# A change to a kernel

A Trainium2 kernel in raw Bass. Each change is traced through the code before it is run; then its result is given, and at the end why.

## The inputs

The reference program's inputs, by name, type and shape:

~~~text
x: float32 [8, 128, 128, 128]
L0_conv_Wq: float32 [128, 128]
L0_conv_bq: float32 [128]
L0_conv_Wk: float32 [128, 128]
L0_conv_bk: float32 [128]
L0_conv_Wv: float32 [128, 128]
L0_conv_bv: float32 [128]
L0_conv_W1: float32 [256, 128]
L0_conv_b1: float32 [256]
L0_conv_W2: float32 [128, 256]
L0_conv_b2: float32 [128]
L1_conv_w_conv1_pw: float32 [128, 128, 1, 1]
L1_conv_b_conv1_pw: float32 [128]
L1_conv_w_conv1_dw: float32 [128, 1, 3, 3]
L1_conv_b_conv1_dw: float32 [128]
L1_conv_w_conv2_g: float32 [16, 8, 3, 3]
L1_conv_b_conv2_g: float32 [16]
L1_conv_w_conv2_pw: float32 [16, 8, 1, 1]
L1_conv_b_conv2_pw: float32 [16]
L1_conv_w_conv211: float32 [16, 128, 1, 1]
L1_conv_b_conv211: float32 [16]
L1_conv_attgamma: float32 [1, 16, 1, 1]
L1_conv_ga1: float32 [1, 128, 1, 1]
L1_conv_selfb: float32 [1, 16, 128]
L1_conv_selfw: float32 [1, 16, 2304]
~~~

## The kernel

This version passes the check below. Parts that the changes do not touch are left out, as marked.

~~~python
from contextlib import ExitStack
import concourse.bass as bass
from concourse import mybir
FP32 = mybir.dt.float32
FP32R = mybir.dt.float32r
ALU = mybir.AluOpType
ACT = mybir.ActivationFunctionType
AXIS_X = mybir.AxisListType.X
C = 128
H = W = 128
GS = 8
WIN = GS * GS
HID = 256
BANK = 512
TILES_PER_IMAGE = H // GS
PAIRS = W // GS // 2
HALF = W // 2
ROWS = 16
BANDS_PER_IMAGE = H // ROWS
PAD = 2
WP = W + 2
XROWS = ROWS + 4
EROWS = ROWS + 2
CHUNK_ROWS = BANK // W
CHUNKS = ROWS // CHUNK_ROWS
PW_CHUNKS = XROWS // CHUNK_ROWS
TAPS = 9
NSET = 16
Q = CHUNKS * TAPS
PRODUCTS = 12
TAP_BUFFERS = 4
HALVES = ((0, 10), (10, 18))
VECTOR_MERGES = tuple(TAPS * j + t for j in range(CHUNKS) for t in (0, 2)) + (4, 22)
POOL_MERGES = tuple(TAPS * j + 6 for j in range(CHUNKS))
OPS = [op for q in range(Q) for op in [("product", q)] + [("merge", q - 2)] * (q - 2 in VECTOR_MERGES)]
OP_COUNT = {op: i + 1 for i, op in enumerate(OPS)}
PARTNERS = {q + 1 for q in VECTOR_MERGES + POOL_MERGES}
TERMS = [q for q in range(Q) if q not in PARTNERS]
VECTOR_TERMS = [q for q in TERMS if q not in POOL_MERGES]
TERM_SLOT = {q: q + (7 if q in POOL_MERGES else 3 if q in VECTOR_MERGES else 1) for q in TERMS}
FIRST_TERM = [min((TERM_SLOT[q], q) for q in TERMS if q // TAPS == j)[1] for j in range(CHUNKS)]
LAST_TERM = [max((TERM_SLOT[q], q) for q in TERMS if q // TAPS == j)[1] for j in range(CHUNKS)]
TERM_COUNT = {q: i + 1 for i, q in enumerate(sorted(VECTOR_TERMS, key=lambda q: (TERM_SLOT[q], q)))}
BACK_SLOTS = [TERM_SLOT[LAST_TERM[j]] + 2 for j in range(CHUNKS)]
ATT_HIGH, ATT_LOW = 23.2, 25
CONV_SLOTS = 18
COEFFICIENT_SLOT = 21
PW_SLOTS = [25, 27, 29, 31, 33]
def at_least(engine, semaphore, value):
    if isinstance(value, int) and value <= 0:
        return
    engine.wait_ge(semaphore, value)
def pipelined(engine, steps, parts, step):
    def peeled(s):
        step([s - k if 0 <= s - k < steps else None for k in range(parts)], s % 2)
    for s in range(4):
        peeled(s)
    with engine.Fori(2, steps // 2) as i:
        for s in range(2):
            step([i * 2 + (s - k) for k in range(parts)], s)
    for s in range(steps, steps + parts - 1):
        peeled(s)
def window_pair(image_rows, pair):
    return image_rows[:, :, 2 * GS * pair:2 * GS * (pair + 1)].rearrange("c h (w v) -> c w h v", w=2)
def score_window(slot, half):
    group, odd = divmod(slot, 2)
    return 4 * group + ((3, 1) if odd else (0, 2))[half]
def windows(in_window_order):
    return in_window_order.rearrange("c w (h v) -> c w h v", v=GS)
def mix_tokens(nc, x, x2, Wq, bq, Wk, bk, Wv, bv, W1, b1, W2, b2):
# ... lines 71 to 73 left out
    with ExitStack() as ctx:
        def sb(name, shape, dt=FP32):
            return ctx.enter_context(nc.sbuf_tensor(name, shape, dt))
        def bank(name, banks=1):
            return ctx.enter_context(nc.psum_tensor(name, [C, banks * BANK], FP32))
        def sem(name):
            return ctx.enter_context(nc.semaphore(name))
        raw = sb("raw", [C, 7, C])
        wT = sb("wT", [C, 7, C])
        ident = sb("ident", [C, C])
        bias_q, bias_k, bias_v, bias_2 = (sb(f"bias_{n}", [C, 1]) for n in "qkv2")
        bias_1 = sb("bias_1", [C, 2])
# ... lines 86 to 100 left out
        xo = [sb(f"xo{p}", [C, GS, W]) for p in range(2)]
        ring = [bank(f"ring{p}") for p in range(2)]
        ps_s = bank("ps_s")
        ps_ta = bank("ps_ta", 2)
        ps_w2 = bank("ps_w2", 2)
        loaded = sem("loaded")
        ident_zero, ident_ready = sem("ident_zero"), sem("ident_ready")
# ... lines 108 to 110 left out
        x_in = [sem(f"x_in{p}") for p in range(2)]
# ... lines 112 to 117 left out
        def input_count(m, p):
            return (m - p) // 2 * 16 + 16 if isinstance(m, int) else (m - p) * 8 + 16
        def half(t, h):
            return t[:, :, HALF * h:HALF * (h + 1)]
        def x_tile(n):
            first = (n % TILES_PER_IMAGE) * GS
            return x[bass.ds(n // TILES_PER_IMAGE, 1), :, bass.ds(first, GS), :].rearrange("b c h w -> (b c) h w")
        def x2_tile(n):
            first = (n % TILES_PER_IMAGE) * GS + PAD
            return x2[bass.ds(n // TILES_PER_IMAGE, 1), :, bass.ds(first, GS), :].rearrange("b c h w -> (b c) h w")
        with nc.Block() as block:
            @block.sync
            def _(sp):
# ... lines 131 to 134 left out
                for m in range(2):
                    sp.dma_start(bias_1[:, m:m + 1], b1[m * C:(m + 1) * C].rearrange("(c a) -> c a", a=1)).then_inc(loaded, 16)
                sp.dma_start(xt[0][:, :, :], x_tile(0)).then_inc(x_in[0], 16)
                sp.dma_start(xt[1][:, :, :], x_tile(1)).then_inc(x_in[1], 16)
                sp.wait_ge(zeros_ready, 1)
                for r in (0, H + PAD):
                    sp.dma_start(x2[:, :, r:r + PAD, :].rearrange("b c h w -> c b (h w)"), zero_rows[:, :, :]).then_inc(zeros_stored, 16)
                def load_and_store(n, p, uses, more=True):
                    if more:
                        sp.wait_ge(x1_ready, 2 * n + 2)
                        sp.dma_start(xt[p][:, :, :], x_tile(n + 2)).then_inc(x_in[p], 16)
                    sp.wait_ge(xo_ready, 2 * n + 2)
                    sp.dma_start(x2_tile(n), xo[p][:, :, :]).then_inc(stored[p], 16)
# ... lines 148 to 156 left out
            def _(pool):
                nc.gpsimd.memset(ident[:, :], 0.0).then_inc(ident_zero, 1)
                pool.wait_ge(ident_zero, 1)
                nc.gpsimd.affine_select(out=ident[:, :], in_=ident[:, :], compare_op=ALU.not_equal, fill=1.0, base=0,
                                        pattern=[[-1, C]], channel_multiplier=1).then_inc(ident_ready, 1)
                nc.gpsimd.memset(zero_rows[:, :, :], 0.0).then_inc(zeros_ready, 1)
                nc.gpsimd.memset(probsT[:, :, :], 0.0).then_inc(zeros_ready, 1)
            @block.tensor
            def _(pe):
                pe.wait_ge(loaded, 16 * 13)
                pe.wait_ge(ident_ready, 1)
                for i in range(7):
                    if i >= 2:
                        pe.wait_ge(wt_ready, i - 1)
                    nc.tensor.matmul(ring[i % 2][:, 0:C], raw[:, i, :], ident[:, :], is_transpose=True,
                                     start=True, stop=True).then_inc(wt_done, 1)
                pe.wait_ge(wt_ready, 7)
                def project(m, p, which):
                    if which == 0:
                        at_least(pe, x_in[p], input_count(m, p))
                    for h in range(2):
                        if which == 0 and isinstance(m, int) and m == 1:
                            pe.wait_ge(qkv_ready, 5 + h)
                        elif which == 0:
                            at_least(pe, gelu_ready, 4 * m - 5 + h)
                        else:
                            pe.wait_ge(qkv_ready, 6 * m + 1 + h)
                        nc.tensor.matmul(ring[h][:, :], wT[:, which, :], half(xt[p], h), start=True, stop=True).then_inc(qkv_done, 1)
                def values(m, p):
                    pe.wait_ge(xw_ready, m + 1)
                    for h in range(2):
                        pe.wait_ge(qkv_ready, 6 * m + 3 + h)
                        for j in range(PAIRS // 2):
                            mm = nc.tensor.matmul(ring[h][:, C * j:C * (j + 1)], xw[:, PAIRS * h + 2 * j:PAIRS * h + 2 * j + 2, :], wT[:, 2, :],
                                                  start=(j == 0), stop=(j == PAIRS // 2 - 1), skip_group_check=True)
                        mm.then_inc(qkv_done, 1)
                def window_scores(m):
                    pe.wait_ge(qkv_ready, 6 * m + 4)
                    at_least(pe, centred, m)
                    for a in range(2):
                        for j in range(PAIRS):
                            w = score_window(j, a)
                            mm = nc.tensor.matmul(ps_s[WIN * a:WIN * (a + 1), WIN * j:WIN * (j + 1)],
                                                  q_sb[:, w, :], k_sb[:, w, :],
                                                  start=(j == 0), stop=(j == PAIRS - 1), skip_group_check=True)
                    mm.then_inc(s_done, 1)
                def transpose_probs(n):
                    pe.wait_ge(probs_ready, n + 1)
                    at_least(pe, x1_ready, 2 * n - 1)
                    for g in range(PAIRS // 2):
                        mm = nc.tensor.matmul(ps_ta[:, C * g:C * (g + 1)], probs[:, 2 * g:2 * g + 2, :], ident[:, :],
                                              is_transpose=True, start=True, stop=True)
                    mm.then_inc(t_done, 1)
                def attend(n, p):
                    pe.wait_ge(probsT_ready, n + 1)
                    pe.wait_ge(qkv_ready, 6 * n + 6)
                    for h in range(2):
                        out = ps_ta[:, BANK * h:BANK * (h + 1)].rearrange("c (h w) -> c h w", h=GS)
                        for j in range(PAIRS // 2):
                            pair = h * PAIRS // 2 + j
                            mm = nc.tensor.matmul(window_pair(out, j), vT[p][:, pair, :], probsT[:, pair, :],
                                                  start=(j == 0), stop=(j == PAIRS // 2 - 1), skip_group_check=True)
                        mm.then_inc(av_done, 1)
                def mlp_up(n, front):
                    pe.wait_ge(x1_ready, 2 * n + 2)
                    for h in range(2):
                        for m in range(2):
# ... lines 224 to 229 left out
                            nc.tensor.matmul(ring[m][:, :], wT[:, 3 + m, :], x1[:, 4 * h:4 * h + 4, :],
                                             start=True, stop=True).then_inc(w1_done, 1)
                def mlp_down(n):
                    for h in range(2):
                        pe.wait_ge(gelu_ready, 4 * n + 2 + 2 * h)
                        at_least(pe, xo_ready, 2 * n - 1 + h)
                        for m in range(2):
                            mm = nc.tensor.matmul(ps_w2[:, BANK * h:BANK * (h + 1)], wT[:, 5 + m, :], hidden[:, h, m, :],
                                                  start=(m == 0), stop=(m == 1))
                        mm.then_inc(w2_done, 1)
                def step(items, p):
                    m, n = items
                    if m is not None:
                        project(m, p, 0)
                        project(m, p, 1)
                    if n is not None:
                        transpose_probs(n)
                    if m is not None:
                        values(m, p)
                    if n is not None:
                        attend(n, 1 - p)
                    if m is not None:
                        window_scores(m)
                    if n is not None:
                        mlp_up(n, m is not None)
                        mlp_down(n)
                pipelined(pe, tiles, 2, step)
            @block.scalar
            def _(act):
                act.wait_ge(loaded, 16 * 13)
                act.wait_ge(zeros_ready, 2)
                def step(items, p):
                    m, n = items
                    if m is not None:
                        at_least(act, s_done, m)
                        for i, (dst, bias) in enumerate(((q_sb, bias_q), (k_sb, bias_k))):
                            for h in range(2):
                                act.wait_ge(qkv_done, 6 * m + 2 * i + h + 1)
                                nc.scalar.activation(windows(dst[:, PAIRS * h:PAIRS * (h + 1), :]),
                                                     ring[h][:, :].rearrange("c (h w v) -> c w h v", h=GS, v=GS),
                                                     ACT.Identity, bias=bias[:, 0:1]).then_inc(qkv_ready, 1)
                    if n is not None:
                        act.wait_ge(t_done, n + 1)
                        at_least(act, av_done, 2 * n)
                        low = ps_ta[WIN:C, 0:BANK].rearrange("l (g b k) -> l g b k", b=2, k=WIN)
                        nc.scalar.activation(probsT[0:WIN, :, 0:WIN], ps_ta[0:WIN, 0:BANK].rearrange("l (j k) -> l j k", k=WIN), ACT.Copy)
                        for b in range(2):
                            a = nc.scalar.activation(probsT[WIN:C, b:PAIRS:2, WIN:C], low[:, :, 1 - b, :], ACT.Copy)
                        a.then_inc(probsT_ready, 1)
                    if m is not None:
                        for h in range(2):
                            act.wait_ge(qkv_done, 6 * m + 5 + h)
                            nc.scalar.activation(vT[p][:, 4 * h:4 * h + 4, :], ring[h][:, :].rearrange("c (h w) -> c h w", h=4),
                                                 ACT.Copy).then_inc(qkv_ready, 1)
                    if n is not None:
                        at_least(act, w2_done, 2 * n)
                        for h in range(2):
                            for i in range(2):
                                act.wait_ge(w1_done, 4 * n + 2 * h + i + 1)
                                nc.scalar.activation(hidden[:, h, i, :], ring[i][:, :], ACT.Gelu,
                                                     bias=bias_1[:, i:i + 1]).then_inc(gelu_ready, 1)
                    if m is not None:
                        act.wait_ge(centred, m + 1)
                        at_least(act, probs_ready, m)
                        nc.scalar.activation(expd[:, :, :], scores[:, :, :], ACT.Exp, scale=scale).then_inc(exp_done, 1)
                pipelined(act, tiles, 2, step)
            @block.vector
            def _(dve):
# ... lines 298 to 300 left out
                def stores_done(n, p):
                    if isinstance(n, int):
                        at_least(dve, stored[p], (n - p) // 2 * 16)
                    else:
                        dve.wait_ge(stored[p], (n - p) * 8)
                def step(items, p):
                    m, n = items
                    if m is not None:
                        dve.wait_ge(x_in[p], input_count(m, p))
                        at_least(dve, qkv_done, 6 * m)
                        nc.vector.tensor_copy(windows(xw[:, :, :]), xt[p][:, :, :].rearrange("c h (w v) -> c w h v", v=GS)).then_inc(xw_ready, 1)
                    if n is not None:
                        at_least(dve, w1_done, 4 * n)
                        at_least(dve, xo_ready, 2 * n)
                        for h in range(2):
                            dve.wait_ge(av_done, 2 * n + h + 1)
                            nc.vector.scalar_tensor_tensor(
                                out=half(x1, h), in0=ps_ta[:, BANK * h:BANK * (h + 1)].rearrange("c (h w) -> c h w", h=GS),
                                scalar=bias_v[:, 0:1], in1=half(xt[1 - p], h), op0=ALU.add, op1=ALU.add).then_inc(x1_ready, 1)
                    if m is not None:
                        s = ps_s[:, :].rearrange("k (j l) -> k j l", l=WIN)
                        dve.wait_ge(s_done, m + 1)
                        nc.vector.reduce_max(row_max[:, :], s, AXIS_X).then_inc(maxed, 1)
                        dve.wait_ge(maxed, m + 1)
                        at_least(dve, exp_done, m)
                        nc.vector.tensor_tensor(scores[:, :, :], s, row_max[:, :].unsqueeze(2).to_broadcast([C, PAIRS, WIN]),
                                                ALU.subtract).then_inc(centred, 1)
                    if n is not None:
                        stores_done(n, 1 - p)
                        for h in range(2):
                            dve.wait_ge(w2_done, 2 * n + h + 1)
                            nc.vector.scalar_tensor_tensor(
                                out=xo[1 - p][:, 4 * h:4 * h + 4, :], in0=ps_w2[:, BANK * h:BANK * (h + 1)].rearrange("c (h w) -> c h w", w=W),
                                scalar=bias_2[:, 0:1], in1=x1[:, 4 * h:4 * h + 4, :], op0=ALU.add, op1=ALU.add).then_inc(xo_ready, 1)
                    if m is not None:
                        dve.wait_ge(exp_done, m + 1)
                        nc.vector.reduce_sum(row_sum[:, :], expd[:, :, :], AXIS_X).then_inc(summed, 1)
                        dve.wait_ge(summed, m + 1)
                        nc.vector.reciprocal(row_inv[:, :], row_sum[:, :]).then_inc(inverted, 1)
                        dve.wait_ge(inverted, m + 1)
                        at_least(dve, t_done, m)
                        nc.vector.tensor_tensor(probs[:, :, :], expd[:, :, :], row_inv[:, :].unsqueeze(2).to_broadcast([C, PAIRS, WIN]),
                                                ALU.mult).then_inc(probs_ready, 1)
                pipelined(dve, tiles, 2, step)
def convolve(nc, x2, out, w_pw, b_pw, w_dw, b_dw, w_g, b_g, w_att, b_att, w_211, b_211, gamma, ga1, selfb, selfw):
    images = out.shape[0]
    bands = images * BANDS_PER_IMAGE
    SLOTS = 2 * TAPS + 1
    with ExitStack() as ctx:
        ctx.enter_context(nc.allow_non_contiguous_dma(reason="small transposed weights"))
        def sb(name, shape, dt=FP32):
            return ctx.enter_context(nc.sbuf_tensor(name, shape, dt))
        def bank(name, banks=1):
            return ctx.enter_context(nc.psum_tensor(name, [C, banks * BANK], FP32))
        def sem(name):
            return ctx.enter_context(nc.semaphore(name))
        ident = sb("ident2", [C, C])
        pw_raw = sb("pw_raw", [C, C])
        pwT = sb("pwT", [C, C])
        bias_pw, bias_dw = sb("bias_pw", [C, 1]), sb("bias_dw", [C, 1])
        dw = sb("dw", [C, TAPS])
# ... lines 362 to 371 left out
        ga_row = sb("ga_row", [C, C])
        basis = sb("basis", [C, SLOTS, C], FP32R)
        flag_top, flag_bottom = sb("flag_top", [C, bands]), sb("flag_bottom", [C, bands])
        bias_top, bias_bottom = sb("bias_top", [C, bands]), sb("bias_bottom", [C, bands])
        xin = [sb(f"xin{p}", [C, XROWS, WP]) for p in range(2)]
        e0 = [sb(f"e0_{p}", [C, XROWS, WP]) for p in range(2)]
        enh = [sb(f"enh{p}", [C, 2, EROWS, WP]) for p in range(2)]
        enh_x = sb("enh_x", [C, ROWS, W])
        tap_sb = [sb(f"tap{i}", [C, HALVES[0][1], W]) for i in range(TAP_BUFFERS)]
        h_sb = sb("h_sb", [C, BANK])
        h_up = sb("h_up", [C, BANK])
        h_prod = sb("h_prod", [C, BANK])
        att_hi = sb("att_hi", [C, BANK], FP32R)
        att_lo = sb("att_lo", [C, BANK], FP32R)
        att = [sb(f"att{p}", [C, CHUNKS, BANK], FP32R) for p in range(2)]
        products = sb("products", [C, PRODUCTS, 2, BANK])
        summedT = [sb(f"summedT{i}", [C, BANK]) for i in range(2)]
        out_sb = sb("out_sb", [C, ROWS, W])
        ps_k = [bank(f"ps_k{i}", 2) for i in range(2)]
        ps_t = [bank(f"ps_t{i}") for i in range(2)]
        ps_f = bank("ps_f")
        ps_m = bank("ps_m")
        loaded, zeroed, ident_ready = sem("loaded2"), sem("zeroed"), sem("ident_ready2")
        mask_step, setup_step, pwT_done, basis_ready = sem("mask_step"), sem("setup_step"), sem("pwT_done"), sem("basis_ready")
        flags_ready = sem("flags_ready")
        x_in = [sem(f"band_in{p}") for p in range(2)]
        pw_done, e0_ready = sem("pw_done"), sem("e0_ready")
        conv_done, h_ready, moved, h_prod_ready = sem("conv_done"), sem("h_ready"), sem("moved"), sem("h_prod_ready")
        att_done, att_hi_ready, att_lo_ready = sem("att_done"), sem("att_hi_ready"), sem("att_lo_ready")
        att_in = [sem(f"att_in{p}") for p in range(2)]
        tap_ready, dw_done, enh_ready, enh_x_ready = sem("tap_ready"), sem("dw_done"), sem("enh_ready"), sem("enh_x_ready")
        swapped = [[sem(f"swapped{p}_{h}") for h in range(2)] for p in range(2)]
        k_done, product_ready, term_done = sem("k_done"), sem("product_ready"), sem("term_done")
        pool_merged, pool_term_done = sem("pool_merged"), sem("pool_term_done")
        sum_done, sumT_ready, back_done, out_ready = sem("sum_done"), sem("sumT_ready"), sem("back_done"), sem("out_ready")
        stored = [sem(f"chunk_stored{j}") for j in range(CHUNKS)]
        LOADS = 7 + CHUNKS * 5 + CHUNKS + 4 * 2
        ring_memory = products[:, :, :, :].rearrange("c a s n -> c (a s n)")
        sw_raw = ring_memory[:, 0:2 * TAPS * C]
        basis_full = ring_memory[:, 2 * TAPS * C:2 * TAPS * C + SLOTS * C].rearrange("c (s n) -> c s n", n=C)
        def rounds(n, p, each):
            return (n - p) // 2 * each if isinstance(n, int) else (n - p) * (each // 2)
        def x_band(n):
            return x2[bass.ds(n // BANDS_PER_IMAGE, 1), :, bass.ds((n % BANDS_PER_IMAGE) * ROWS, XROWS), :].rearrange("b c h w -> (b c) h w")
        def out_chunk(n, j):
            first = (n % BANDS_PER_IMAGE) * ROWS + CHUNK_ROWS * j
            return out[bass.ds(n // BANDS_PER_IMAGE, 1), :, bass.ds(first, CHUNK_ROWS), :].rearrange("b c h w -> (b c) h w")
        with nc.Block() as block:
            @block.sync
            def _(sp):
                sp.wait_ge(zeroed, 1)
                count = [0]
                def load(dst, src):
                    sp.dma_start(dst, src).then_inc(loaded, 16)
                    count[0] += 1
                def column(v):
                    return v.rearrange("(c a) -> c a", a=1)
# ... lines 429 to 448 left out
                def swap_channels(m, p, h):
                    sp.wait_ge(enh_ready, 2 * m + h + 1)
                    lo, hi = HALVES[h]
                    for i in range(2):
                        sp.dma_start(enh[p][i:C:2, 1, lo:hi, :], enh[p][1 - i:C:2, 0, lo:hi, :]).then_inc(swapped[p][h], 16)
                def loads(m, p):
                    at_least(sp, enh_x_ready, m - 1)
                    sp.dma_start(xin[p][:, :, 1:W + 1], x_band(m)).then_inc(x_in[p], 16)
                def attention_rows(m, p):
                    sp.wait_ge(att_hi_ready, m + 1)
                    for block_row, src in ((0, att_hi), (1, att_hi), (2, att_lo), (3, att_lo)):
                        if block_row == 2:
                            sp.wait_ge(att_lo_ready, m + 1)
                        for j in range(CHUNKS):
                            sp.dma_start(att[p][32 * block_row:32 * block_row + NSET, j, :].bitcast(FP32),
                                         src[32 * j:32 * j + NSET, :].bitcast(FP32)).then_inc(att_in[p], 16)
                def store(n, j):
                    sp.wait_ge(out_ready, CHUNKS * n + j + 1)
                    sp.dma_start(out_chunk(n, j), out_sb[:, CHUNK_ROWS * j:CHUNK_ROWS * (j + 1), :]).then_inc(stored[j], 16)
                def step(items, p):
                    l, m, n, o = items
                    b = 1 - p
                    if n is not None:
                        swap_channels(n, p, 1)
                    if o is not None:
                        store(o, CHUNKS - 1)
                    if l is not None:
                        loads(l, p)
                    if n is not None:
                        store(n, 0)
                    if m is not None:
                        swap_channels(m, b, 0)
                        attention_rows(m, b)
                    if n is not None:
                        store(n, 1)
                        store(n, 2)
# ... lines 485 to 488 left out
            def _(pool):
# ... lines 490 to 500 left out
                nc.gpsimd.memset(g_mask[:, :], 1.0)
                nc.gpsimd.memset(ident[:, :], 0.0).then_inc(zeroed, 1)
                pool.wait_ge(zeroed, 1)
                nc.gpsimd.affine_select(out=ident[:, :], in_=ident[:, :], compare_op=ALU.not_equal, fill=1.0, base=0,
                                        pattern=[[-1, C]], channel_multiplier=1).then_inc(ident_ready, 1)
                nc.gpsimd.affine_select(out=g_mask[:, :], in_=g_mask[:, :], compare_op=ALU.is_ge, fill=0.0, base=0,
# ... lines 507 to 515 left out
                def add_tap(m, p, h, t):
                    lo, hi = HALVES[h]
                    add = (TAPS - 1) * h + t - 1
                    pool.wait_ge(tap_ready, 2 * TAPS * m + TAPS * h + t + 1)
                    at_least(pool, dw_done, 2 * (TAPS - 1) * m + add)
                    own = enh[p][:, 0, lo:hi, 1:W + 1]
                    nc.gpsimd.tensor_tensor(own, own, tap_sb[add % TAP_BUFFERS][:, 0:hi - lo, :], ALU.add).then_inc(dw_done, 1)
                def add_input(n, p):
                    pool.wait_ge(dw_done, 2 * (TAPS - 1) * (n + 1))
                    at_least(pool, sum_done, CHUNKS * n)
                    nc.gpsimd.tensor_tensor(enh_x[:, :, :], enh[p][:, 0, 1:ROWS + 1, 1:W + 1],
                                            xin[p][:, 2:ROWS + 2, 1:W + 1], ALU.add).then_inc(enh_x_ready, 1)
                def merge(n, index):
                    q = POOL_MERGES[index]
                    pool.wait_ge(product_ready, len(OPS) * n + OP_COUNT["product", q + 1])
                    lead = products[:, q % PRODUCTS, :, :]
                    nc.gpsimd.tensor_tensor(lead, lead, products[:, (q + 1) % PRODUCTS, :, :], ALU.add).then_inc(pool_merged, 1)
                def step(items, p):
                    l, m, n, o = items
                    b = 1 - p
                    def taps(h, first, last):
                        if m is not None:
                            for t in range(first, last):
                                add_tap(m, b, h, t)
                    if o is not None:
                        merge(o, 3)
                    taps(0, 1, 3)
                    if n is not None:
                        add_input(n, p)
                        merge(n, 0)
                    taps(0, 3, 7)
                    if n is not None:
                        merge(n, 1)
                    taps(0, 7, TAPS)
                    taps(1, 1, 4)
                    if n is not None:
                        merge(n, 2)
                    taps(1, 4, TAPS)
                pipelined(pool, bands, 4, step)
            @block.tensor
            def _(pe):
                pe.wait_ge(loaded, 16 * (LOADS))
                pe.wait_ge(ident_ready, 1)
                nc.tensor.matmul(ps_m[:, 0:C], pw_raw[:, :], ident[:, :], is_transpose=True, start=True, stop=True).then_inc(pwT_done, 1)
                pe.wait_ge(basis_ready, 1)
                def pointwise(m, p, c):
                    if c == 0:
                        pe.wait_ge(x_in[p], rounds(m, p, 16) + 16)
                        at_least(pe, att_lo_ready, m)
                    else:
                        pe.wait_ge(e0_ready, PW_CHUNKS * m + c)
                    nc.tensor.matmul(ps_m[:, :], pwT[:, :], xin[p][:, CHUNK_ROWS * c:CHUNK_ROWS * (c + 1), 1:W + 1],
                                     start=True, stop=True).then_inc(pw_done, 1)
                def group_taps(m, p, first, last):
                    for i in range(first, last):
                        t, j = divmod(i, CHUNKS)
                        if i == 0:
                            pe.wait_ge(e0_ready, PW_CHUNKS * m + PW_CHUNKS)
                        dy, dx = divmod(t, 3)
                        r = 1 + CHUNK_ROWS * j + dy
                        mm = nc.tensor.matmul(ps_m[32 * j:32 * j + 32, :], gT[:, t, :], xin[p][:, r:r + CHUNK_ROWS, dx:dx + W],
                                              start=(t == 0), stop=(t == TAPS - 1))
                        if i == TAPS * CHUNKS - 1:
                            mm.then_inc(conv_done, 1)
                def coefficients(m):
                    pe.wait_ge(h_prod_ready, m + 1)
                    nc.tensor.matmul(ps_m[:, :], attA[:, :, :], h_prod[:, :], start=True, stop=False)
                    nc.tensor.matmul(ps_m[:, :], attB[:, :, :], h_sb[:, :], start=False, stop=True).then_inc(att_done, 1)
                def basis_kernels(n, p, q):
                    j, t = divmod(q, TAPS)
                    if q >= 2:
                        pe.wait_ge(product_ready, len(OPS) * n + OP_COUNT["product", q - 2])
                    else:
                        at_least(pe, product_ready, len(OPS) * (n - 1) + OP_COUNT["product", q + Q - 2])
                    for s in range(2):
                        mm = nc.tensor.matmul(ps_k[q % 2][:, BANK * s:BANK * (s + 1)], basis[:, 2 * t + s, :], att[p][:, j, :],
                                              start=True, stop=True)
                    mm.then_inc(k_done, 1)
                def add_term(n, q):
                    j = q // TAPS
                    if q in POOL_MERGES:
                        pe.wait_ge(pool_merged, len(POOL_MERGES) * n + POOL_MERGES.index(q) + 1)
                    else:
                        kind = "merge" if q in VECTOR_MERGES else "product"
                        pe.wait_ge(product_ready, len(OPS) * n + OP_COUNT[kind, q])
                    if q == FIRST_TERM[j]:
                        at_least(pe, sumT_ready, CHUNKS * n + j - 1)
                    for s in range(2):
                        for r in range(CHUNK_ROWS):
                            mm = nc.tensor.matmul(ps_t[j % 2][:, C * r:C * (r + 1)], products[:, q % PRODUCTS, s, C * r:C * (r + 1)],
                                                  ident[:, :], is_transpose=True, start=(q == FIRST_TERM[j] and s == 0 and r == 0),
                                                  stop=False, skip_group_check=True)
                    mm.then_inc(pool_term_done if q in POOL_MERGES else term_done, 1)
                    if q == LAST_TERM[j]:
                        if j == 0:
                            pe.wait_ge(enh_x_ready, n + 1)
                        for r in range(CHUNK_ROWS):
                            mm = nc.tensor.matmul(ps_t[j % 2][:, C * r:C * (r + 1)], enh_x[:, CHUNK_ROWS * j + r, :], ident[:, :],
                                                  is_transpose=True, start=False, stop=(r == CHUNK_ROWS - 1), skip_group_check=True)
                        mm.then_inc(sum_done, 1)
                def back(n, p, j):
                    at_least(pe, out_ready, CHUNKS * n + j)
                    nc.tensor.matmul(ps_f[:, :], basis[:, SLOTS - 1, :], att[p][:, j, :], start=True, stop=False, skip_group_check=True)
                    pe.wait_ge(sumT_ready, CHUNKS * n + j + 1)
                    for r in range(CHUNK_ROWS):
                        mm = nc.tensor.matmul(ps_f[:, C * r:C * (r + 1)], summedT[j % 2][:, C * r:C * (r + 1)], ident[:, :],
                                              is_transpose=True, start=False, stop=(r == CHUNK_ROWS - 1), skip_group_check=True)
                    mm.then_inc(back_done, 1)
                def step(items, p):
                    l, m, n, o = items
                    b = 1 - p
                    for q in range(Q):
                        if n is not None and q + 2 < Q:
                            basis_kernels(n, p, q + 2)
                        elif m is not None and q + 2 >= Q:
                            if q + 2 == Q:
                                pe.wait_ge(att_in[b], rounds(m, b, 256) + 256)
                            basis_kernels(m, b, q + 2 - Q)
                        for band, parity, slot in ((o, b, q + Q), (n, p, q)):
                            if band is not None:
                                for at in sorted(TERMS, key=lambda at: (TERM_SLOT[at], at)):
                                    if TERM_SLOT[at] == slot:
                                        add_term(band, at)
                                if slot in BACK_SLOTS:
                                    back(band, parity, BACK_SLOTS.index(slot))
                        if m is not None:
                            if q < CONV_SLOTS:
                                group_taps(m, b, 2 * q, 2 * q + 2)
                            if q == COEFFICIENT_SLOT:
                                coefficients(m)
                        if l is not None and q in PW_SLOTS:
                            pointwise(l, p, PW_SLOTS.index(q))
                pipelined(pe, bands, 4, step)
            @block.scalar
            def _(act):
                act.wait_ge(flags_ready, 1)
                def e0_rows(m, p, c):
                    act.wait_ge(pw_done, PW_CHUNKS * m + c + 1)
                    if c == 0:
                        at_least(act, tap_ready, 2 * TAPS * (m - 1))
                    ps = ps_m[:, :].rearrange("c (h w) -> c h w", w=W)
                    pieces = [(0, 4, bias_pw[:, 0:1])]
                    if c == 0:
                        pieces = [(0, 2, bias_top[:, bass.ds(m, 1)]), (2, 4, bias_pw[:, 0:1])]
                    if c == PW_CHUNKS - 1:
                        pieces = [(0, 2, bias_pw[:, 0:1]), (2, 4, bias_bottom[:, bass.ds(m, 1)])]
                    for lo, hi, bias in pieces:
                        a = nc.scalar.activation(e0[p][:, CHUNK_ROWS * c + lo:CHUNK_ROWS * c + hi, 1:W + 1], ps[:, lo:hi, :],
                                                 ACT.Identity, bias=bias)
                    a.then_inc(e0_ready, 1)
                def h_rows(m):
                    act.wait_ge(conv_done, m + 1)
                    nc.scalar.activation(h_sb[:, :], ps_m[:, :], ACT.Identity, bias=bias_h[:, 0:1]).then_inc(h_ready, 1)
                def att_high(m, p):
                    act.wait_ge(att_done, m + 1)
                    if isinstance(m, int) and m == 0:
                        pass
                    else:
                        act.wait_ge(att_in[1 - p], rounds(m - 1, 1 - p, 256) + 256)
                    nc.scalar.activation(att_hi[:, :], ps_m[:, :], ACT.Identity, bias=bias_att[:, 0:1]).then_inc(att_hi_ready, 1)
                def clear_outside(m, p, h):
                    act.wait_ge(dw_done, (TAPS - 1) * (2 * m + h + 1))
                    row, flag = ((0, flag_top), (EROWS - 1, flag_bottom))[h]
                    nc.scalar.activation(enh[p][:, 0, row, 1:W + 1], enh[p][:, 0, row, 1:W + 1], ACT.Copy,
                                         scale=flag[:, bass.ds(m, 1)]).then_inc(enh_ready, 1)
                def sum_out(n, j):
                    act.wait_ge(sum_done, CHUNKS * n + j + 1)
                    at_least(act, back_done, CHUNKS * n + j - 1)
                    nc.scalar.activation(summedT[j % 2][:, :], ps_t[j % 2][:, :], ACT.Copy).then_inc(sumT_ready, 1)
                def chunk_out(n, j):
                    act.wait_ge(back_done, CHUNKS * n + j + 1)
                    at_least(act, stored[j], 16 * n)
                    nc.scalar.activation(out_sb[:, CHUNK_ROWS * j:CHUNK_ROWS * (j + 1), :],
                                         ps_f[:, :].rearrange("c (h w) -> c h w", w=W), ACT.Copy).then_inc(out_ready, 1)
                def tap_product(m, p, h, t):
                    dy, dx = divmod(t, 3)
                    lo, hi = HALVES[h]
                    src = e0[p][:, lo + dy:hi + dy, dx:dx + W]
                    if t == 0:
                        if h == 0:
                            act.wait_ge(e0_ready, PW_CHUNKS * m + PW_CHUNKS)
                            at_least(act, enh_x_ready, m - 1)
                            for swap in swapped[p]:
                                at_least(act, swap, rounds(m, p, 32))
                            at_least(act, product_ready, len(OPS) * (m - 1))
                        nc.scalar.activation(enh[p][:, 0, lo:hi, 1:W + 1], src, ACT.Identity, bias=bias_dw[:, 0:1],
                                             scale=dw[:, 0:1]).then_inc(tap_ready, 1)
                    else:
                        add = (TAPS - 1) * h + t - 1
                        at_least(act, dw_done, 2 * (TAPS - 1) * m + add + 1 - TAP_BUFFERS)
                        nc.scalar.activation(tap_sb[add % TAP_BUFFERS][:, 0:hi - lo, :], src, ACT.Copy, scale=dw[:, t:t + 1]).then_inc(tap_ready, 1)
                TIMES = ([(at, tap_product, 1, (0, t)) for t, at in enumerate((0, 0.1, 2, 3, 10, 12, 13.5, 15, 17))] +
                         [(at, tap_product, 1, (1, t)) for t, at in enumerate((19.5, 20, 21.5, 23, 25, 27.5, 29, 30.5, 32))] +
                         [(TERM_SLOT[LAST_TERM[j]] + 1, sum_out, 2, (j,)) for j in range(CHUNKS)] +
                         [(BACK_SLOTS[j] + 1, chunk_out, 2, (j,)) for j in range(CHUNKS)] +
                         [(at + 1, e0_rows, 0, (c,)) for c, at in enumerate(PW_SLOTS)] +
                         [(CONV_SLOTS + 0.5, h_rows, 1, ()), (ATT_HIGH, att_high, 1, ()),
                          (22, clear_outside, 1, (0,)), (Q + 1, clear_outside, 1, (1,))])
                def step(items, p):
                    for at, action, part, args in sorted(TIMES, key=lambda entry: entry[0] % Q):
                        k = part + (at >= Q)
                        if items[k] is not None:
                            if action in (sum_out, chunk_out, h_rows):
                                action(items[k], *args)
                            else:
                                action(items[k], (p + k) % 2, *args)
                pipelined(act, bands, 4, step)
            @block.vector
            def _(dve):
# ... lines 725 to 734 left out
                for t in range(TAPS):
                    for i in range(2):
                        for s in range(2):
                            col = 2 * TAPS * i + TAPS * (i ^ s) + t
                            nc.vector.tensor_tensor(basis_full[:, 2 * t + s, :].rearrange("n (g i) -> n g i", i=2)[:, :, i:i + 1],
                                                    by_group[:, :, col:col + 1], ga[:, :, i:i + 1], ALU.mult)
                nc.vector.tensor_tensor(basis_full[:, SLOTS - 1, :], sb_raw[:, :], ga_row[:, :], ALU.mult).then_inc(setup_step, 1)
                dve.wait_ge(setup_step, 1)
                nc.vector.tensor_copy(basis[:, :, :], basis_full[:, :, :]).then_inc(setup_step, 1)
                dve.wait_ge(setup_step, 2)
                for r in (32, 96):
                    nc.vector.tensor_tensor(basis[r:r + 32, :, :], basis_full[r:r + 32, :, :], basis[r:r + 32, :, :].bitcast(FP32),
                                            ALU.subtract)
                dve.wait_ge(pwT_done, 1)
                nc.vector.tensor_copy(pwT[:, :], ps_m[:, 0:C]).then_inc(basis_ready, 1)
                def buffer_free(n, q):
                    before, at = (n, q - PRODUCTS) if q >= PRODUCTS else (n - 1, q - PRODUCTS + Q)
                    if at in POOL_MERGES:
                        at_least(dve, pool_term_done, len(POOL_MERGES) * before + POOL_MERGES.index(at) + 1)
                    elif at in VECTOR_TERMS:
                        at_least(dve, term_done, len(VECTOR_TERMS) * before + TERM_COUNT[at])
                    elif at - 1 in POOL_MERGES:
                        at_least(dve, pool_merged, len(POOL_MERGES) * before + POOL_MERGES.index(at - 1) + 1)
                    else:
                        at_least(dve, product_ready, len(OPS) * before + OP_COUNT["merge", at - 1])
                def product(n, p, q):
                    j, t = divmod(q, TAPS)
                    dy, dx = divmod(t, 3)
                    r = CHUNK_ROWS * j + dy
                    dve.wait_ge(k_done, Q * n + q + 1)
                    buffer_free(n, q)
                    nc.vector.tensor_tensor(products[:, q % PRODUCTS, :, :].rearrange("c s (h w) -> c s h w", w=W),
                                            ps_k[q % 2][:, :].rearrange("c (s h w) -> c s h w", s=2, w=W),
                                            enh[p][:, :, r:r + CHUNK_ROWS, dx:dx + W], ALU.mult).then_inc(product_ready, 1)
                def merge(n, q):
                    dve.wait_ge(product_ready, len(OPS) * n + OP_COUNT["product", q + 1])
                    lead = products[:, q % PRODUCTS, :, :]
                    nc.vector.tensor_tensor(lead, lead, products[:, (q + 1) % PRODUCTS, :, :], ALU.add).then_inc(product_ready, 1)
                def step(items, p):
                    l, m, n, o = items
                    for q in range(Q):
                        if m is not None and q == 19:
                            dve.wait_ge(h_ready, m + 1)
                        if n is not None:
                            if q in (0, 2 * TAPS):
                                dve.wait_ge(swapped[p][q > 0], rounds(n, p, 32) + 32)
                            product(n, p, q)
                            if ("merge", q - 2) in OPS:
                                merge(n, q - 2)
                        if m is not None:
                            if q == 19:
                                nc.vector.stream_shuffle(h_up[:, :], h_sb[:, :],
                                                         [(i + NSET // 2) % 32 for i in range(32)]).then_inc(moved, 1)
                            if q == 20:
                                dve.wait_ge(moved, m + 1)
                                nc.vector.tensor_tensor(h_prod[:, :], h_sb[:, :], h_up[:, :], ALU.mult).then_inc(h_prod_ready, 1)
                            if q == ATT_LOW:
                                dve.wait_ge(att_hi_ready, m + 1)
                                nc.vector.scalar_tensor_tensor(out=att_lo[:, :], in0=ps_m[:, :], scalar=bias_att[:, 0:1],
                                                               in1=att_hi[:, :].bitcast(FP32), op0=ALU.add,
                                                               op1=ALU.subtract).then_inc(att_lo_ready, 1)
                pipelined(dve, bands, 4, step)
def build(nc, x, Wq, bq, Wk, bk, Wv, bv, W1, b1, W2, b2, w_pw, b_pw, w_dw, b_dw, w_g, b_g, w_att, b_att,
          w_211, b_211, gamma, ga1, selfb, selfw, out):
    scratch = nc.dram_tensor("layer0_out", (x.shape[0], C, H + 2 * PAD, W), FP32, kind="Internal").ap()
    mix_tokens(nc, x, scratch, Wq, bq, Wk, bk, Wv, bv, W1, b1, W2, b2)
    convolve(nc, scratch, out, w_pw, b_pw, w_dw, b_dw, w_g, b_g, w_att, b_att, w_211, b_211, gamma, ga1, selfb, selfw)
_INPUTS = ["x", "L0_conv_Wq", "L0_conv_bq", "L0_conv_Wk", "L0_conv_bk", "L0_conv_Wv", "L0_conv_bv", "L0_conv_W1",
# ... lines 803 to 805 left out
def kernel(**inputs):
    import numpy as np
    import concourse.bacc as bacc
    from concourse.bass_utils import run_bass_kernel_spmd
    nc = bacc.Bacc("TRN2", target_bir_lowering=False, num_devices=1)
    arrays, args = {}, []
    for name in _INPUTS:
        a = np.ascontiguousarray(inputs[name])
        arrays[f"in_{name}"] = a
        args.append(nc.dram_tensor(f"in_{name}", a.shape, mybir.dt.from_np(a.dtype), kind="ExternalInput").ap())
    out = nc.dram_tensor("out", inputs["x"].shape, FP32, kind="ExternalOutput").ap()
# ... lines 817 to 820 left out
~~~

## The check

Each version is built for the chip and then run in the instruction-level simulator with its race detector on. The run must end, and the outputs must be finite and agree with the reference within bounds. A version can fail by a data race, a semaphore race, a deadlock, NaN or inf, wrong values, a read of memory that it has not written, or a refusal by the build. The simulator fills memory that was never written with NaN and refuses most reads of bytes that still belong to an earlier tile.

## Change 1, to the kernel above

~~~diff
--- before.py
+++ after.py
@@ -30,22 +30,22 @@
 PRODUCTS = 12
 TAP_BUFFERS = 4
 HALVES = ((0, 10), (10, 18))
-VECTOR_MERGES = tuple(TAPS * j + t for j in range(CHUNKS) for t in (0, 2)) + (4, 22)
-POOL_MERGES = tuple(TAPS * j + 6 for j in range(CHUNKS))
+VECTOR_MERGES = (0, 2, 9, 11, 18, 20, 27, 29, 4, 22)
+POOL_MERGES = (6, 15, 24, 33)
 OPS = [op for q in range(Q) for op in [("product", q)] + [("merge", q - 2)] * (q - 2 in VECTOR_MERGES)]
 OP_COUNT = {op: i + 1 for i, op in enumerate(OPS)}
 PARTNERS = {q + 1 for q in VECTOR_MERGES + POOL_MERGES}
 TERMS = [q for q in range(Q) if q not in PARTNERS]
 VECTOR_TERMS = [q for q in TERMS if q not in POOL_MERGES]
-TERM_SLOT = {q: q + (7 if q in POOL_MERGES else 3 if q in VECTOR_MERGES else 1) for q in TERMS}
+TERM_SLOT = dict(zip(TERMS, (5, 8, 10, 16, 12, 14, 18, 19, 19, 23, 22, 23, 24, 27, 32, 28, 30, 36, 37, 37, 42, 39)))
 FIRST_TERM = [min((TERM_SLOT[q], q) for q in TERMS if q // TAPS == j)[1] for j in range(CHUNKS)]
 LAST_TERM = [max((TERM_SLOT[q], q) for q in TERMS if q // TAPS == j)[1] for j in range(CHUNKS)]
 TERM_COUNT = {q: i + 1 for i, q in enumerate(sorted(VECTOR_TERMS, key=lambda q: (TERM_SLOT[q], q)))}
-BACK_SLOTS = [TERM_SLOT[LAST_TERM[j]] + 2 for j in range(CHUNKS)]
+BACK_SLOTS = [20, 25, 35, 46]
 ATT_HIGH, ATT_LOW = 23.2, 25
-CONV_SLOTS = 18
+CONV_SLOTS = [1, 2, 3, 3, 4, 4, 5, 7, 9, 10, 11, 12, 12, 13, 13, 15, 18, 19]
 COEFFICIENT_SLOT = 21
-PW_SLOTS = [25, 27, 29, 31, 33]
+PW_SLOTS = [25, 28, 29, 31, 33]
 def at_least(engine, semaphore, value):
     if isinstance(value, int) and value <= 0:
         return
@@ -639,8 +639,9 @@
                                 if slot in BACK_SLOTS:
                                     back(band, parity, BACK_SLOTS.index(slot))
                         if m is not None:
-                            if q < CONV_SLOTS:
-                                group_taps(m, b, 2 * q, 2 * q + 2)
+                            for k, at in enumerate(CONV_SLOTS):
+                                if at == q:
+                                    group_taps(m, b, 2 * k, 2 * k + 2)
                             if q == COEFFICIENT_SLOT:
                                 coefficients(m)
                         if l is not None and q in PW_SLOTS:
@@ -709,7 +710,7 @@
                          [(TERM_SLOT[LAST_TERM[j]] + 1, sum_out, 2, (j,)) for j in range(CHUNKS)] +
                          [(BACK_SLOTS[j] + 1, chunk_out, 2, (j,)) for j in range(CHUNKS)] +
                          [(at + 1, e0_rows, 0, (c,)) for c, at in enumerate(PW_SLOTS)] +
-                         [(CONV_SLOTS + 0.5, h_rows, 1, ()), (ATT_HIGH, att_high, 1, ()),
+                         [(CONV_SLOTS[-1] + 0.5, h_rows, 1, ()), (ATT_HIGH, att_high, 1, ()),
                           (22, clear_outside, 1, (0,)), (Q + 1, clear_outside, 1, (1,))])
                 def step(items, p):
                     for at, action, part, args in sorted(TIMES, key=lambda entry: entry[0] % Q):
~~~

### Trace

1. The diff, in order.
   - `VECTOR_MERGES` and `POOL_MERGES` become literals. They feed `OPS`, `PARTNERS` and `TERMS`.
   - `TERM_SLOT` becomes a zip with 22 literals. It sets the PE slot of every `add_term` (`products`, `ps_t`, `term_done`, `pool_term_done`, `sum_done`).
   - `BACK_SLOTS` becomes `[20, 25, 35, 46]` (`ps_f`, `back_done`, `out_ready`).
   - `CONV_SLOTS` becomes an 18-entry list ending in 18, 19 (`ps_m`, `conv_done`).
   - `PW_SLOTS` moves its second entry from 27 to 28 (`ps_m`, `pw_done`, `e0_ready`).
   - PE `step` walks the list and issues `group_taps(m, b, 2 * k, 2 * k + 2)`.
   - ACT's `h_rows` time becomes `CONV_SLOTS[-1] + 0.5` = 19.5.

2. Merge literals. The old comprehension gives 0,2,9,11,18,20,27,29 and then 4,22, and the pool list gives 6,15,24,33. Both are identical to the new literals, so `len(OPS)` stays 36 + 10 = 46.

3. `TERM_SLOT`. `PARTNERS` has 14 members, so `TERMS` has 22, which matches the 22 values. The map is 0:5, 2:8, 4:10, 6:16, 8:12 | 9:14, 11:18, 13:19, 14:19, 15:23, 17:22 | 18:23, 20:24, 22:27, 24:32, 26:28 | 27:30, 29:36, 31:37, 32:37, 33:42, 35:39. `FIRST_TERM` is 0, 9, 18, 27 and `LAST_TERM` is 6, 15, 24, 33.

4. Can counts of two bands mix on `term_done`? The last vector term of band n-1 is at slot 39, which is q=3 of the next step. Band n starts at slot 5, so all 18 counts of the older band come first. Pool terms run 42 (q=6) and then 16. The sort key in `TERM_COUNT` is the PE's own sort key. The counts are consistent.

5. Can the product ring of 12 block? `product(q)` waits for term q-12 at slot S. PE passes the basis wait of slot S only after product S (`basis_kernels(n, p, q + 2)` waits for `"product", q - 2` of its own argument). So S must be at most at+11. The tightest cases are 6:16 against 17, 11:18 against 22, 15:23 against 26, 24:32 against 35, 29:36 against 40 and 33:42 against 44. All hold.

6. `ps_t` banks. Chunk 2 starts at slot 23 and waits `sumT_ready` 4n+1, which `sum_out` 0 (time 17) supplies. Chunk 3 starts at 30 and waits 4n+2, from `sum_out` 1 (time 24). `start` is set only on the chunk's first matmul, and chunks j and j+1 use different banks, so the Trainium skill's rule on written bits being cleared over a whole bank (the PSUM page) does no harm here.

7. `BACK_SLOTS`. `back` 2 is at 35, so `chunk_out` 2 gets time 36, part 3, the start of the next ACT step, after `tap_product` (0,0). SP sits in `store(n, 2)` until then. Does that tap need something SP has yet to issue? It needs the swaps of band n, both issued before `store(n, 2)`, plus `enh_x_ready` and `product_ready` of band n, which do not depend on that store. No cycle arises. `back` 3 at q=10 waits `out_ready` 4n+3, from time 0, and `sumT_ready` from time 43-36=7. Also satisfied.

8. `CONV_SLOTS`. The entries are 1,2,3,3,4,4,5,7,9,10,11,12,12,13,13,15,18,19, which is 18 entries, so taps 0..35 are issued in ascending order. k=0 at q=1 issues taps 0,1; k=9 at q=10 issues 18,19; k=17 at q=19 issues 34,35. Only `if i == TAPS * CHUNKS - 1` (i=35) increments `conv_done`, so it now rises at PE q=19. In the old code it rose at q=17.

9. Who waits for it, and where? ACT's `h_rows` does `act.wait_ge(conv_done, m + 1)` and then increments `h_ready`. DVE's loop has, ahead of the product:
   `if m is not None and q == 19: dve.wait_ge(h_ready, m + 1)`
   followed by `product(n, p, q)`. So product 19 of band n is behind `h_ready` of band m.

10. What stands before the taps in PE's slot 19? `basis_kernels(n, p, q + 2)` with argument 21 comes first in the iteration. Its first line is `pe.wait_ge(product_ready, len(OPS) * n + OP_COUNT["product", q - 2])`, that is product 19. `OP_COUNT["product", 19]` is 20 products plus merges 0,2,4,9,11 = 25.

11. Run it by hand. Peeled step s=1: m=0 and n=None, so no basis kernel of band n is issued at q=19. The taps go through, and DVE's wait is met. Step s=2: l=2, m=1, n=0.
    - DVE finishes q=18: 19 products and 5 merges, so `product_ready` = 24. At q=19 it waits for `h_ready` ≥ 2, and the value is 1.
    - PE at q=17 and q=18 needs products 17 and 18, both there. At q=19 `basis_kernels(0, 0, 21)` waits for `product_ready` ≥ 25, and the value is 24.
    - ACT waits in `h_rows(1)` for `conv_done` ≥ 2. The value is 1, because tap 35 is issued only after PE's wait.

12. Could another increment open the ring? `product_ready` is raised only by DVE's `product` and `merge`, both behind its wait. `h_ready` is raised only by `h_rows`, and `conv_done` only by tap 35. The instruction queues do not help: a matmul behind an unmet wait in program order is never issued. The cycle DVE → ACT → PE → DVE is closed. Under the old placement at q=17, PE needed only product 17, which DVE computes before its wait at q=19.

13. Remaining places. `PW_SLOTS` 28 puts `e0_rows` 1 at time 29, before pointwise 2 at slot 29 needs it through `e0_ready`, and ACT order stays ascending. `coefficients` at q=21 follows `h_prod_ready` from DVE q=20, which would be fine if reached. No new operand shape or buffer appears, and no space changes.

14. Weighing. Term counts, ring reuse and bank sharing all close. The last convolution pair moved to slot 19 makes a cycle of waits that does not depend on timing and is met at the first step with both m and n present, band 0's product 19. Nothing found earlier in execution fails first. The partly left-out parts (`kernel`, `mlp_up`) do not bear on this. The forecast is a deadlock.

Verdict before the run: it deadlocks (chance of passing: 3 in 100).

### Result

The version deadlocked.

~~~text
DeadlockException: Deadlock detected!
simulate(): machine quiescent with 46 timeline(s) still parked — deadlock:
  core 0 I-1248: parked on SemWait { wait: SyncWait { sync_type: semaphore, id: 166, ant_name: Some("out_ready"), wait_mode: sem_ge_imm, wait_value: Some(1), wait_reg: None }, receive_overhead_ns: 0 }
  core 0 I-1703: parked on SemWait { wait: SyncWait { sync_type: semaphore, id: 150, ant_name: Some("tap_ready"), wait_mode: sem_ge_imm, wait_value: Some(29), wait_reg: None }, receive_overhead_ns: 8 }
  core 0 I-2383: parked on SemWait { wait: SyncWait { sync_type: semaphore, id: 159, ant_name: Some("product_ready"), wait_mode: sem_ge_imm, wait_value: Some(25), wait_reg: None }, receive_overhead_ns: 29 }
~~~

## Trying a fix

Steps 9 to 11 found this fault: `product_ready` 25 is PE's wait before argument 21. `tap_ready` 29 is Pool's half 1, tap 1 of band 1, behind ACT's `h_rows`; `out_ready` 1 is SP's `store(0, 0)`. The printed message is cut.

~~~diff
--- before.py
+++ after.py
@@ -44,5 +44,5 @@
 BACK_SLOTS = [20, 25, 35, 46]
 ATT_HIGH, ATT_LOW = 23.2, 25
-CONV_SLOTS = [1, 2, 3, 3, 4, 4, 5, 7, 9, 10, 11, 12, 12, 13, 13, 15, 18, 19]
+CONV_SLOTS = [1, 2, 3, 3, 4, 4, 5, 7, 9, 10, 11, 12, 12, 13, 13, 15, 18, 18]
 COEFFICIENT_SLOT = 21
 PW_SLOTS = [25, 28, 29, 31, 33]
~~~

Tap 35 now follows PE's wait for product 18, which DVE issues before its `h_ready` wait at q=19, so the cycle opens. `h_rows` moves to 18.5, still after the taps and `sum_out` at 17, none of which needs product 19. The list keeps 18 entries in order. The risk is a second fault later in the step, from the new `TERM_SLOT`, `BACK_SLOTS` or `PW_SLOTS`; their waits, recounted, close, so a pass is likely. Chance of passing: 93 in 100.

The patched version passed the check.

The run confirms that moving the last pair from 19 to 18 cures the deadlock, and that no second fault was hidden behind it on the simulator; the patched version was not run on a chip. No wait is added. What it gives up is one placement: taps 34 and 35 lose their own slot and share 18 with taps 32 and 33. The other new slots stand, tested together and not one by one.

## Why change 1 failed

The rule comes from the code: work that raises a signal has to stand in its queue ahead of any wait for something that can be made only after that signal, by its waiter or by an engine that waits on the waiter in turn. Before the change q=17 protected these lines: there PE needed only product 17, which DVE makes before its wait for `h_ready`. A chip would be expected to hang too (not run): the Trainium skill's page on debugging hangs names an unsatisfiable set of semaphore waits as a cause.

The trace in hindsight. The forecast of a deadlock was right. Steps 9 to 12 decided it and hold: the DVE wait ahead of product 19, PE's wait ahead of taps 34 and 35, the hand run at m=1, n=0, and the finding that nothing else opens the ring. The 22 terms, 18 vector terms and 46 ops also recount. The failing run stops in band 0, so it could not test steps 4 to 7 and 13 beyond that point. The patched version keeps the slots that those steps judge and passes, which agrees with them. The lines that close the cycle are all printed.

To carry over. When work that signals another engine is moved to a later slot of a hand-made schedule, list the waits now ahead of it in its own queue and check that none needs an item that is issued only after that signal, by the waiting engine or, as with DVE behind ACT here, by another engine that waits on it in turn.
